# A change to a kernel

A Trainium2 kernel in raw Bass. Each change is traced through the code before it is run; then its result is given, and at the end why.

## The inputs

From the reference program:

~~~python
kernel_name = 'mk_flamingo_gated_d1_seqx_r2_c07e27'
~~~

The reference program's inputs, by name, type and shape:

~~~text
x: float32 [32, 100, 512]
ctx_1024: float32 [32, 722, 512]
g_xattn: float32 [1]
g_ffn: float32 [1]
L0_xattn_wq: float32 [512, 512]
L0_xattn_bq: float32 [512]
L0_xattn_wk: float32 [512, 512]
L0_xattn_bk: float32 [512]
L0_xattn_wv: float32 [512, 512]
L0_xattn_bv: float32 [512]
L0_xattn_wo: float32 [512, 512]
L0_xattn_bo: float32 [512]
L0_ffn_g_info: float32 [12, 2, 512]
L0_ffn_W_qkv: float32 [512, 1536]
L0_ffn_W_proj: float32 [512, 512]
L0_ffn_b_proj: float32 [512]
~~~

## The kernel

This version passes the check below. Parts that the changes do not touch are left out, as marked.

~~~python
from contextlib import ExitStack
import numpy as np
import concourse.bass as bass
from concourse import mybir
F32 = mybir.dt.float32
F32R = mybir.dt.float32r
ALU = mybir.AluOpType
ACT = mybir.ActivationFunctionType
AX = mybir.AxisListType
P = 128
B, S, D = 32, 100, 512
C = 722
H, HD = 16, 32
KT = D // P
HPT = P // HD
REG = 5
ROWS = B * S
# ... lines 18 to 21 left out
class Tally:
    def __init__(self, sem, base=0):
        self.sem, self.base, self.n = sem, base, 0
# ... lines 25 to 27 left out
    def wait(self, engine, back=0):
        engine.wait_ge(self.sem, self.base + (self.n - back))
class Memory:
    def __init__(self, nc, ctx, prefix):
        self.nc, self.ctx, self.prefix = nc, ctx, prefix
    def sb(self, name, shape, dt=F32):
        return self.ctx.enter_context(self.nc.sbuf_tensor(self.prefix + name, shape, dt))
    def ps(self, name, shape):
        return self.ctx.enter_context(self.nc.psum_tensor(self.prefix + name, shape, F32))
    def sem(self, name):
        return self.ctx.enter_context(self.nc.semaphore(self.prefix + name))
# ... lines 39 to 46 left out
def three_products(pe, out, left_hi, left_lo, right_hi, right_lo, first, last):
    pe.matmul(out, left_hi, right_hi, start=first, stop=False)
    pe.matmul(out, left_hi, right_lo, start=False, stop=False)
    return pe.matmul(out, left_lo, right_hi, start=False, stop=last)
class Shared:
# ... lines 52 to 78 stand in the diff
        stats, moments = m.sb("stats", [S, GB, 6]), m.sb("moments", [S, GB, 2])
        std, rstd = m.sb("std", [S, GB]), m.sb("rstd", [S, GB])
        normed = m.sb("normed", [S, GB, D])
# ... lines 82 to 85 left out
        bank = [m.ps(f"bank{i}", [P, 512]) for i in range(8)]
        turned, product = bank[:4], bank[4:]
        loaded, w_split, rows_in = m.sem("loaded"), m.sem("w_split"), m.sem("rows_in")
# ... lines 89 to 91 left out
        xt_hi_ready, xt_lo_ready = m.sem("xt_hi_ready"), m.sem("xt_lo_ready")
# ... lines 93 to 107 stand in the diff
            sp.dma_start(w_raw[:], wq.rearrange("(k p) n -> p k n", p=P)).then_inc(loaded, 16)
            sp.dma_start(bias[:], bq.rearrange("(k p) -> p k", p=P), allow_slow_non_contiguous=True).then_inc(loaded, 16)
            sp.dma_start(ident[:], ident_dram).then_inc(shared.ident_in, 16)
            def load(g):
                sp.wait_ge(normed_ready, g)
                sp.dma_start(rows[:], x_groups[g]).then_inc(rows_in, 16)
# ... lines 114 to 119 left out
            def body(g, odd, *at_the_end):
                if not at_the_end:
# ... lines 122 to 130 stand in the diff
        @block.vector
        def _(dve):
            dve.memset(eps[:], EPS).then_inc(eps_set, 1)
            STEPS = GB + GB + 1
            def normalise(g, follows=True):
                step = Tally(dve_step, g * STEPS)
                dve.wait_ge(rows_in, g * 16 + 16)
# ... lines 138 to 152 left out
            def split_rows(g, odd):
                for k in range(KT):
                    dve.wait_ge(xt_hi_ready, g * KT + k + 1)
                    dve.tensor_tensor(xt_lo[odd][:, k, :], turned[k][:, 0:GS], xt_hi[odd][:, k, :],
                                      ALU.subtract).then_inc(xt_lo_ready, 1)
            def split_queries(g, odd):
                for k in range(KT):
                    dve.wait_ge(q_hi_ready, g * KT + k + 1)
                    dve.scalar_tensor_tensor(q_lo[odd][:, k, :], product[k][:, 0:GS], bias[:, k:k + 1],
                                             q_hi[odd][:, k, :], ALU.add, ALU.subtract).then_inc(q_lo_ready, 1)
            def body(g, odd, more_turns=True, more_rows=True):
                if more_turns:
                    split_rows(g + 1, 1 - odd)
                if more_rows:
                    normalise(g + 2)
                split_queries(g, odd)
            normalise(0, False)
            dve.wait_ge(loaded, 32)
            dve.wait_ge(w_split, 1)
# ... lines 172 to 178 stand in the diff
            def roots(g):
                act.wait_ge(dve_step, g * (2 * GB + 1) + 2 * GB)
                act.activation(std[:], moments[:, :, 1], ACT.Sqrt, bias=eps[0:S, :]).then_inc(act_std, 1)
            def split_rows(g, odd):
                for k in range(KT):
                    act.wait_ge(turned_ready, g * KT + k + 1)
                    act.activation(xt_hi[odd][:, k, :], turned[k][:, 0:GS], ACT.Copy).then_inc(xt_hi_ready, 1)
# ... lines 186 to 192 left out
            def body(g, odd, more_turns=True, more_rows=True):
                if more_turns:
                    split_rows(g + 1, 1 - odd)
                if more_rows:
                    roots(g + 2)
                split_queries(g, odd)
            roots(0)
            act.wait_ge(loaded, 32)
# ... lines 201 to 207 stand in the diff
            def turn(g):
# ... lines 209 to 214 left out
            def project(g, odd, follows):
                pe.wait_ge(xt_lo_ready, g * KT + KT)
                for n in range(KT):
                    if follows:
                        pe.wait_ge(q_lo_ready, (g - 1) * KT + n + 1)
                    for k in range(KT):
                        cols = slice(n * P, (n + 1) * P)
# ... lines 222 to 224 left out
            def body(g, odd, more_turns=True, more_rows=True):
                if more_turns:
                    pe.wait_ge(xt_lo_ready, g * KT + KT)
                    turn(g + 1)
                project(g, odd, not (isinstance(g, int) and g == 0))
            turn(0)
# ... lines 231 to 237 stand in the diff
MAX_HALVES = (slice(0, HALF), slice(C - HALF, C))
STACK = 3 * HD
# ... lines 240 to 246 stand in the diff
def front_plan():
    plan, peaks = [], 0
    parts = [(t, p) for t in range(CT) for p in range(V_PARTS)]
# ... lines 250 to 255 stand in the diff
            if peaks % HPT == 2 and peaks > HPT:
                plan.append(("shift", peaks // HPT - 1, 0))
# ... lines 258 to 299 stand in the diff
        prob = [m.sb(f"prob{i}", [P, CT, S]) for i in range(2)]
        parted = [m.sb(f"parted{i}", [P, CT, 2, S], F32R) for i in range(PR)]
        mixed = m.sb("mixed", [VW, H, S])
        work = [m.ps(f"work{i}", [P, 512]) for i in range(2)]
# ... lines 304 to 311 stand in the diff
        peak_full, peak_done = m.sem("peak_full"), m.sem("peak_done")
        shift_full, shift_done = m.sem("shift_full"), m.sem("shift_done")
        scores_full, exp_hi_done, exp_done = m.sem("scores_full"), m.sem("exp_hi_done"), m.sem("exp_done")
# ... lines 315 to 320 stand in the diff
            heads = slice(half * H // 2, (half + 1) * H // 2)
            for n, part in enumerate((0, 0, 1)):
                src = q_parts[part].rearrange("(h d) n -> d h n", d=HD)[:, heads, bass.ds(b * S, S)]
                engine.dma_start(f32(q_stack[n * HD:(n + 1) * HD, heads, :]), src).then_inc(q_in[half], 16)
        @block.sync
        def _(sp):
            sp.dma_start(neg_ident[:], neg_ident_dram).then_inc(consts_in, 16)
            sp.dma_start(key_bias[:], bk.rearrange("(k p) -> p k", p=P), allow_slow_non_contiguous=True).then_inc(consts_in, 16)
            def stack_keys(n):
                for j in range(HPT):
                    for place, part in enumerate((k_hi, k_lo, k_hi)):
                        sp.dma_start(f32(k_stack[place * HD:(place + 1) * HD, n * HPT + j, 0:C]),
                                     f32(part[n % 2][j * HD:(j + 1) * HD, :])).then_inc(k_in[n], 16)
            def store_mix(b):
                sp.wait_ge(mixed_done, (b + 1) * (H // HG))
                for n in range(2):
                    dst = mix_parts[n].rearrange("(h d) n -> d h n", d=HD)[:, :, bass.ds(b * S, S)]
# ... lines 338 to 380 stand in the diff
                    if kind == "values":
# ... lines 382 to 391 stand in the diff
                            before = (n + 2) % KT
                            times = 0 if b is None else b + 1
                            act.wait_ge(k_in[before], (times + (1 if n >= 2 else 0)) * 16 * 3 * HPT)
                        cols = HALVES[half]
                        ins = act.activation(k_hi[n % 2][:, cols], bank[:, 0:cols.stop - cols.start],
                                             ACT.Identity, bias=key_bias[:, n:n + 1])
                    ins.then_inc(work_hi, 1)
                elif kind == "scores":
                    act.wait_ge(scores_full, b * H + i + 1)
                    logits = pair[i % 2][:, :, 0:CT // 2 * S].rearrange("p a (t s) -> p a t s", s=S)
                    if i >= PR:
                        act.wait_ge(mix_done, b * H + i - PR + 1)
# ... lines 404 to 407 left out
                    act.activation(prob[i % 2][:, :, :].rearrange("p (a t) s -> p a t s", a=2), logits,
# ... lines 409 to 435 stand in the diff
                    if kind == "values":
                        r = c_rows(i)
# ... lines 438 to 449 stand in the diff
                        ins = dve.scalar_tensor_tensor(k_lo[n % 2][:, cols], bank[:, 0:cols.stop - cols.start],
                                                       key_bias[:, n:n + 1], k_hi[n % 2][:, cols],
                                                       ALU.add, ALU.subtract)
                    ins.then_inc(work_lo, 1)
# ... lines 454 to 463 left out
                elif kind == "scores":
                    dve.wait_ge(exp_done, b * H + i + 1)
                    if i >= PR:
                        dve.wait_ge(mix_done, b * H + i - PR + 1)
# ... lines 468 to 470 left out
                elif kind == "mix" and i % HG == HG - 1:
# ... lines 472 to 474 left out
                        dve.wait_ge(stored, b * 48)
# ... lines 476 to 526 stand in the diff
                elif kind == "peak":
# ... lines 528 to 543 left out
                elif kind == "scores":
# ... lines 545 to 547 left out
                        pe.wait_ge(peak_done, b * H + H - 1 + i)
# ... lines 549 to 557 stand in the diff
                    g, at = divmod(i, HG)
                    if i == 0:
                        pe.wait_ge(shift_done, b * KT + KT)
                        pe.wait_ge(work_lo, work_use("values", CT - 1, b)[1] + 1)
                    if at == 0 and g >= 2:
# ... lines 563 to 583 stand in the diff
X1_STEPS = 4
SIM_STEPS = 6
def stage_rows(nc, shared, x, mix_parts, prob_sums, inverses, bv, g_xattn, bo, g_info, w_qkv, x1_dram, qk_parts, values_dram,
               sim_dram):
# ... lines 588 to 594 stand in the diff
        guide, guide_sq = m.sb("guide", [P, D]), m.sb("guide_sq", [P, D])
# ... lines 596 to 611 left out
        qk_hi = [m.sb(f"{name}_hi", [P, KT, P], F32R) for name in ("q", "k")]
        qk_lo = [m.sb(f"{name}_lo", [P, KT, P], F32R) for name in ("q", "k")]
        turned_x, mixed = m.ps("turned_x", [P, KT, P]), m.ps("mixed", [P, D])
# ... lines 615 to 621 stand in the diff
        a_step, a_joined, a_hi, a_lo, a_mixed = m.sem("a_step"), m.sem("a_joined"), m.sem("a_hi"), m.sem("a_lo"), m.sem("a_mixed")
# ... lines 623 to 631 left out
        def _(sp):
            by_row = lambda dram: dram.rearrange("h (a n) -> (h a) n", a=P // H)
# ... lines 634 to 640 stand in the diff
                    sp.dma_start(parts[:, n, :, :], src).then_inc(a_in, 16)
            def load_inverses(t):
                for j in range(HPT):
                    src = inverses.rearrange("(k a) n -> a k n", a=HPT)[j:j + 1, :, bass.ds(t * P, P)]
                    sp.dma_start(parts[j * HD:(j + 1) * HD, 2, :, :], repeated(src, 0, HD)).then_inc(a_in, 16)
            def load_parts(t):
# ... lines 647 to 652 stand in the diff
            sp.dma_start(by_row(inverses), sums[:]).then_inc(inv_stored, 16)
            sp.wait_ge(inv_stored, 16)
            load_inverses(0)
            sp.dma_start(gate[:], row_of(g_xattn, P)).then_inc(consts_in, 16)
            sp.dma_start(gate_bias[:], row_of(bo, P)).then_inc(consts_in, 16)
            sp.dma_start(guide[:], repeated(g_info[0, 0:1, :], 0, P)).then_inc(consts_in, 16)
# ... lines 659 to 685 left out
            def body(t, follows=True, more_parts=True):
                if follows:
                    store_qk(t - 1)
                store_x1(t + 1)
                load_x(t + 2)
                if more_parts:
                    sp.wait_ge(a_joined, t + 3)
                    load_parts(t + 3)
                store_values(t)
# ... lines 695 to 709 left out
        def _(pool):
            pool.wait_ge(consts_in, 64)
# ... lines 712 to 723 left out
            with pool.Fori(1, TILES) as t:
                join_attn(t, True)
# ... lines 726 to 736 stand in the diff
            act.activation(gate[:], gate[:], ACT.Tanh).then_inc(act_setup, 1)
            act.wait_ge(set_up, 2)
            act.activation(guide_norm[:, 1, :], guide_norm[:, 0, :], ACT.Sqrt).then_inc(act_setup, 1)
            def split_attn(t, follows=True):
# ... lines 741 to 743 left out
                act.activation(at_hi[:], attn[:], ACT.Copy).then_inc(a_hi, 1)
# ... lines 745 to 747 left out
            def split_normed(t):
                act.wait_ge(n_turned, t + 1)
                act.activation(nt_hi[:], turned_x[:], ACT.Copy).then_inc(n_hi, 1)
            def queries(t, stored_before):
# ... lines 752 to 755 left out
                act.activation(qkv[:, 0, :], product[0][:], ACT.Copy).then_inc(q_out, 1)
            def keys(t):
                act.wait_ge(kv_full, 2 * t + 1)
                act.activation(qkv[:, 1, :], product[1][:], ACT.Copy).then_inc(kv_out, 1)
            def values(t, stored_before):
# ... lines 761 to 773 left out
            def body(t, before=2, more_attn=True):
                split_normed(t)
                if before:
                    split_qk(t - 1, before > 1)
                root(t + 1)
                queries(t, before > 0)
                if more_attn:
                    split_attn(t + 2)
                query_root(t)
                keys(t)
                values(t, before > 0)
# ... lines 785 to 802 left out
        def _(dve):
            dve.wait_ge(sums_in, 16)
# ... lines 805 to 811 stand in the diff
            by_head = guide[:].rearrange("p (h d) -> p h d", d=HD)
# ... lines 813 to 824 left out
            def split_attn(t):
                dve.wait_ge(a_hi, t + 1)
                dve.tensor_tensor(at_lo[:], attn[:], at_hi[:], ALU.subtract).then_inc(a_lo, 1)
# ... lines 828 to 878 left out
            def body(t, before=2, more_attn=True):
                split_normed(t)
                if before:
                    split_qk(t - 1, before > 1)
                residual(t + 1, True)
                if more_attn:
                    split_attn(t + 2)
                similarity(t, query_sums(t), before > 0)
# ... lines 887 to 937 left out
            def body(t, before=2):
                turn_normed(t)
                if before:
                    turn_qk(t - 1, before > 1)
                mix_attn(t + 1)
                project_all(t, before > 0)
# ... lines 944 to 954 left out
SIDE = REG + 1
QR = S + SIDE
PAIRS = B // 2
QUAD = 4
QUADS = B // QUAD
SCORE_ROWS = STACK + 2
QUERIES_AT = S
TW = QUERIES_AT + S + 2 * SIDE
A_PAIR_LOADS = 10
def stage_self(nc, shared, qk_parts, values_dram, sim_dram, x1_dram, table_dram, g_ffn, w_proj, b_proj, fold_dram,
               out):
    with ExitStack() as ctx:
        m = Memory(nc, ctx, "s_")
        ident = shared.ident
        fold = m.sb("fold", [QR, 2, S])
        raw = m.sb("raw", [P, KT, D])
        w_hi, w_lo = m.sb("w_hi", [P, KT, D], F32R), m.sb("w_lo", [P, KT, D], F32R)
# ... lines 972 to 979 left out
        q_stack = [m.sb(f"q_stack{i}", [SCORE_ROWS, H, 2 * QR], F32R) for i in range(2)]
        k_stack = [m.sb(f"k_stack{i}", [SCORE_ROWS, H, 2 * S], F32R) for i in range(2)]
        unit_column = m.sb("unit_column", [STACK, 1])
        values = [m.sb(f"values{i}", [S, D]) for i in range(2)]
# ... lines 984 to 994 left out
        consts_in, w_in = m.sem("consts_in"), m.sem("w_in")
# ... lines 996 to 1006 left out
        cleared = m.sem("cleared")
        block = ctx.enter_context(nc.Block())
        def all_batches(engine, body):
            for i in range(QUAD):
                body(i, i, i // 2, i, False)
            with engine.Fori(1, QUADS - 1) as u:
                for i in range(QUAD):
                    body(u * QUAD + i, i, u * 2 + i // 2, QUAD, False)
            for i in range(QUAD):
                body(B - QUAD + i, i, (B - QUAD + i) // 2, QUAD, i == QUAD - 1)
# ... lines 1017 to 1057 left out
            def body(b, i, pair, before, last, more_x1=True, more_values=True, more_pairs=True):
                odd = i % 2
                if before:
                    store(b - 1, 1 - odd)
                    if more_x1:
                        load_x1(b + 1, 1 - odd)
                if more_values:
                    sp.wait_ge(mix_full, b + 1)
                    load_values(b + 2, odd)
                if odd == 0 and more_pairs:
                    sp.wait_ge(scored, (b + 2) * HPT)
                    load_pair(b + QUAD, i // 2)
# ... lines 1070 to 1124 left out
            def body(b, i, pair, before, last):
                odd = i % 2
                if not last:
                    exponentials(b + 1, 1 - odd, 0, before > 0)
                    exponentials(b + 1, 1 - odd, 1)
                turn_back(b, 2)
                if not last:
                    exponentials(b + 1, 1 - odd, 2)
                    exponentials(b + 1, 1 - odd, 3)
# ... lines 1134 to 1206 left out
            def body(b, i, pair, before, last):
                odd = i % 2
                turn_back(b, 0)
                if not last:
                    shift_of(b + 1, 0)
                turn_back(b, 1)
                if not last:
                    shift_of(b + 1, 1)
                if before:
                    split_mix(b - 1)
                invert(b, odd)
                if not last:
                    shift_of(b + 1, 2)
                turn_back(b, 3)
                if not last:
                    shift_of(b + 1, 3)
                if before:
                    result(b - 1, 1 - odd, (pair if odd else pair - 1) if before > 2 else None)
                weigh(b)
# ... lines 1226 to 1233 left out
        def _(pe):
# ... lines 1235 to 1258 left out
            def mix(b, n, odd):
                for k in range(KT):
                    cols = slice((k * HPT + n) * HD, (k * HPT + n + 1) * HD)
# ... lines 1262 to 1281 left out
            def body(b, i, pair, before, last, step):
                odd, at = i % 2, (i + 1) % QUAD
                if before:
                    pe.wait_ge(pt_act, b)
                turn_probs(b, 0)
                if not last:
                    score(b + 1, at, 0, step + (i + 1) // QUAD)
                if before:
                    pe.wait_ge(pt_dve, 3 * b)
                turn_probs(b, 1)
                if not last:
                    score(b + 1, at, 1, step)
                if before:
                    fold_mix(b - 1, 1 - odd, before > 1)
                pe.wait_ge(pt_dve, 3 * b + 1)
                pe.wait_ge(v_in[odd], 16 * pair + 16)
                mix(b, 0, odd)
                turn_probs(b, 2)
                if not last:
                    score(b + 1, at, 2, step)
                if before:
                    project(b - 1, 0)
                pe.wait_ge(pt_dve, 3 * b + 2)
                mix(b, 1, odd)
                turn_probs(b, 3)
                if not last:
                    score(b + 1, at, 3, step)
                pe.wait_ge(pt_act, b + 1)
                mix(b, 2, odd)
                if before:
                    project(b - 1, 1)
                pe.wait_ge(pt_dve, 3 * b + 3)
                mix(b, 3, odd)
# ... lines 1315 to 1327 left out
def flamingo_block(nc, x, ctx_1024, g_xattn, g_ffn, wq, bq, wk, bk, wv, bv, wo, bo, g_info, w_qkv, w_proj, b_proj,
                   ident, neg_ident, fold, out):
    q_parts = nc.dram_tensor("q_parts", [2, D, ROWS], F32).ap()
    mix_parts = nc.dram_tensor("mix_parts", [2, D, ROWS], F32).ap()
    prob_sums = nc.dram_tensor("prob_sums", [H, ROWS], F32).ap()
    inverses = nc.dram_tensor("inverses", [H, ROWS], F32).ap()
    x1 = nc.dram_tensor("x1", [ROWS, D], F32).ap()
    qk_parts = nc.dram_tensor("qk_parts", [4, D, ROWS], F32).ap()
    values = nc.dram_tensor("values", [ROWS, D], F32).ap()
    sim = nc.dram_tensor("sim", [ROWS, 1], F32).ap()
    tables = nc.dram_tensor("tables", [B, 2, TW], F32).ap()
# ... lines 1339 to 1346 stand in the diff
                   out.rearrange("b s d -> (b s) d"))
INPUTS = ["x", "ctx_1024", "g_xattn", "g_ffn", "L0_xattn_wq", "L0_xattn_bq", "L0_xattn_wk", "L0_xattn_bk",
          "L0_xattn_wv", "L0_xattn_bv", "L0_xattn_wo", "L0_xattn_bo", "L0_ffn_g_info", "L0_ffn_W_qkv",
          "L0_ffn_W_proj", "L0_ffn_b_proj"]
def kernel(**inputs):
# ... lines 1352 to 1354 left out
    for odd in range(2):
        rows, copies = (0, S) if odd else (SIDE, 0)
        for q in range(S):
            fold[odd, rows + q, q] = 0.5 if q < REG else 1.0
# ... lines 1359 to 1364 stand in the diff
    args = [nc.dram_tensor(f"in_{name}", a.shape, mybir.dt.from_np(a.dtype), kind="ExternalInput").ap()
            for name, a in arrays.items()]
# ... lines 1367 to 1370 left out
~~~

## The check

Each version is built for the chip and then run in the instruction-level simulator with its race detector on. The run must end, and the outputs must be finite and agree with the reference within bounds. A version can fail by a data race, a semaphore race, a deadlock, NaN or inf, wrong values, a read of memory that it has not written, or a refusal by the build. The simulator fills memory that was never written with NaN and refuses most reads of bytes that still belong to an earlier tile.

## Change 1, to the kernel above

~~~diff
--- before.py
+++ after.py
@@ -52,27 +52,30 @@
     def __init__(self, nc, ctx):
         m = Memory(nc, ctx, "e_")
         self.ident = m.sb("ident", [P, P])
-        self.rows = m.sb("rows", [P, CT, D])
-        self.raw_w = [m.sb(f"raw_w{n}", [P, KT, D]) for n in range(2)]
-        self.ident_in, self.rows_in = m.sem("ident_in"), m.sem("rows_in")
-        self.w_in = [m.sem(f"w_in{n}") for n in range(2)]
-    def load_rows(self, engine, context, b):
-        whole = (CT - 1) * P
-        engine.dma_start(self.rows[:, 0:CT - 1, :], context[b, 0:whole, :].rearrange("(t p) d -> p t d", p=P)
-                         ).then_inc(self.rows_in, 16)
-        engine.dma_start(self.rows[0:C_LAST, CT - 1, :], context[b, whole:C, :]).then_inc(self.rows_in, 16)
-    def load_weights(self, engine, weights):
-        for n, w in enumerate(weights):
-            engine.dma_start(self.raw_w[n][:], w.rearrange("(k p) n -> p k n", p=P)).then_inc(self.w_in[n], 16)
+        self.stage = m.sb("stage", [P, KT * C])
+        self.columns = self.stage[:].rearrange("p (k c) -> p k c", k=KT)
+        self.raw_wo = self.stage[:, 0:KT * D].rearrange("p (k n) -> p k n", k=KT)
+        self.ident_in, self.columns_in, self.wo_in = m.sem("ident_in"), m.sem("columns_in"), m.sem("wo_in")
+    def load_columns(self, engine, context, b):
+        engine.dma_start(self.columns, context[b].rearrange("(k p) c -> p k c", p=P)).then_inc(self.columns_in, 16)
+    def load_wo(self, engine, wo):
+        engine.dma_start(self.raw_wo, wo.rearrange("(k p) n -> p k n", p=P)).then_inc(self.wo_in, 16)
+class CrossWeights:
+    def __init__(self, nc, ctx):
+        m = Memory(nc, ctx, "w_")
+        self.hi = [m.sb(f"{name}_hi", [P, KT, D], F32R) for name in ("wk", "wv")]
+        self.lo = [m.sb(f"{name}_lo", [P, KT, D], F32R) for name in ("wk", "wv")]
+        self.hi_done, self.lo_done = m.sem("hi_done"), m.sem("lo_done")
 GB = 4
 GROUPS = B // GB
 GS = GB * S
-def stage_queries(nc, shared, x, wq, bq, ident_dram, q_parts, context, wk, wv):
+def stage_queries(nc, shared, cross_w, x, wq, bq, ident_dram, q_parts, context, wk, wv):
     with ExitStack() as ctx:
         m = Memory(nc, ctx, "q_")
         ident = shared.ident
         w_raw = m.sb("w_raw", [P, KT, D])
         w_hi, w_lo = m.sb("w_hi", [P, KT, D], F32R), m.sb("w_lo", [P, KT, D], F32R)
+        cross_raw = [m.sb(f"{name}_raw", [P, KT, D]) for name in ("wk", "wv")]
         bias = m.sb("bias", [P, KT])
         eps = m.sb("eps", [P, 1])
         rows = m.sb("rows", [S, GB, D])
@@ -93,15 +96,20 @@
         product_ready = m.sem("product_ready")
         q_hi_ready, q_lo_ready = m.sem("q_hi_ready"), m.sem("q_lo_ready")
         stored = [m.sem(f"stored{i}") for i in range(2)]
+        cross_in = [m.sem(f"{name}_in") for name in ("wk", "wv")]
         block = ctx.enter_context(nc.Block())
         x_groups = x.rearrange("(g r) s d -> g s r d", r=GB)
-        def all_groups(engine, body):
+        def all_groups(engine, body, split_cross=None):
             body(0, 0)
+            if split_cross:
+                split_cross(0)
             with engine.Fori(0, (GROUPS - 4) // 2) as u:
                 body(u * 2 + 1, 1)
                 body(u * 2 + 2, 0)
             for g in range(GROUPS - 3, GROUPS):
                 body(g, g % 2, g + 1 < GROUPS, g + 2 < GROUPS)
+                if split_cross and g == GROUPS - 3:
+                    split_cross(1)
         @block.sync
         def _(sp):
             sp.dma_start(rows[:], x_groups[0]).then_inc(rows_in, 16)
@@ -122,9 +130,10 @@
                     load(g + 3)
                 store(g, odd)
             load(1)
-            shared.load_rows(sp, context, 0)
             load(2)
-            shared.load_weights(sp, (wk, wv))
+            for n, w in enumerate((wk, wv)):
+                sp.dma_start(cross_raw[n][:], w.rearrange("(k p) n -> p k n", p=P)).then_inc(cross_in[n], 16)
+            shared.load_columns(sp, context, 0)
             all_groups(sp, body)
             for odd in range(2):
                 sp.wait_ge(stored[odd], 16 * GROUPS)
@@ -172,7 +181,11 @@
             dve.tensor_tensor(w_lo[:], w_raw[:], w_hi[:], ALU.subtract).then_inc(w_split, 1)
             split_rows(0, 0)
             normalise(1)
-            all_groups(dve, body)
+            def split_cross(n):
+                dve.wait_ge(cross_w.hi_done, n + 1)
+                dve.tensor_tensor(cross_w.lo[n][:], cross_raw[n][:], cross_w.hi[n][:], ALU.subtract
+                                  ).then_inc(cross_w.lo_done, 1)
+            all_groups(dve, body, split_cross)
         @block.scalar
         def _(act):
             act.wait_ge(eps_set, 1)
@@ -201,7 +214,10 @@
             act.activation(w_hi[:], w_raw[:], ACT.Copy).then_inc(w_split, 1)
             split_rows(0, 0)
             roots(1)
-            all_groups(act, body)
+            def split_cross(n):
+                act.wait_ge(cross_in[n], 16)
+                act.activation(cross_w.hi[n][:], cross_raw[n][:], ACT.Copy).then_inc(cross_w.hi_done, 1)
+            all_groups(act, body, split_cross)
         @block.tensor
         def _(pe):
             pe.wait_ge(shared.ident_in, 16)
@@ -231,7 +247,6 @@
             pe.wait_ge(w_split, 2)
             all_groups(pe, body)
 CT = -(-C // P)
-CPAD = CT * P
 C_LAST = C - (CT - 1) * P
 HALF = (C // 2 + 1) // 2 * 2
 HALVES = (slice(0, HALF), slice(HALF, C))
@@ -240,7 +255,7 @@
 SROWS = STACK + HPT
 VW = 2 * HD + 2
 HG = 2
-PR = 4
+PR = 3
 V_PARTS, K_PARTS = 4, 2
 V_HELD = 4
 PARTS = {"values": V_PARTS, "keys": K_PARTS}
@@ -250,6 +265,8 @@
     spread = len(parts) - V_HELD
     for n, (t, p) in enumerate(parts[:spread]):
         plan.append(("values", t, p))
+        if p == V_PARTS - 1 and t < KT:
+            plan.append(("split", t, 0))
         while peaks < H and peaks * spread < n * H:
             plan.append(("peak", peaks, 0))
             peaks += 1
@@ -258,42 +275,39 @@
     plan += [("peak", n, 0) for n in range(peaks, H)]
     held = [("values", t, p) for t, p in parts[spread:]]
     return plan + held[:2] + [("scores", 0, 0)] + held[2:]
-WORK = [("turn", t) for t in range(CT)] + [("keys", n) for n in range(2 * KT)]
-FIRST_WORK = [(kind, i, p) for kind, i in WORK for p in range(PARTS.get(kind, 1))]
-WORK_AFTER = (1, 1, 2, 1, 1, 1, 1, 2, 1, 1, 2, 1, 1, 2, 1, 1, 1, 1)
+KEY_WORK = [("keys", n, p) for n in range(2 * KT) for p in range(K_PARTS)]
+WORK_AFTER = (1, 1, 1, 1, 1, 1, 0, 1, 1, 1, 0, 1, 1, 1, 1, 1, 1, 1)
 def batch_plan(with_next):
-    plan = front_plan()
+    plan = [piece for piece in front_plan() if with_next or piece[0] != "split"]
     for h in range(H + 2):
         if 0 < h < H:
             plan.append(("scores", h, 0))
         if with_next:
             at = sum(WORK_AFTER[:h])
-            plan += FIRST_WORK[at:at + WORK_AFTER[h]]
+            plan += KEY_WORK[at:at + WORK_AFTER[h]]
         if h == 1:
             plan.append(("shift", KT - 1, 0))
         if h >= 2:
             plan.append(("mix", h - 2, 0))
     return plan
-A_USES = CT + CT + 2 * KT
-A_FIRST = CT + 2 * KT
+A_USES = CT + 2 * KT
+A_FIRST = 2 * KT
 def work_use(kind, index, b):
     if kind == "values":
         return index, A_FIRST + b * A_USES + index
-    at = WORK.index((kind, index))
-    return (at, at) if b is None else (CT + at, A_FIRST + b * A_USES + CT + at)
-def stage_cross(nc, shared, context, bk, neg_ident_dram, q_parts, mix_parts, prob_sums, next_weights):
+    return (index, index) if b is None else (CT + index, A_FIRST + b * A_USES + CT + index)
+def stage_cross(nc, shared, cross_w, context, bk, neg_ident_dram, q_parts, mix_parts, prob_sums, wo):
     with ExitStack() as ctx:
         m = Memory(nc, ctx, "c_")
-        ident, rows, raw_w = shared.ident, shared.rows, shared.raw_w
-        rows_in, w_in = shared.rows_in, shared.w_in
+        ident, columns, columns_in = shared.ident, shared.columns, shared.columns_in
+        (wk_hi, wv_hi), (wk_lo, wv_lo) = cross_w.hi, cross_w.lo
         neg_ident = m.sb("neg_ident", [HPT, HPT])
-        wk_hi, wk_lo = m.sb("wk_hi", [P, KT, D], F32R), m.sb("wk_lo", [P, KT, D], F32R)
-        wv_hi, wv_lo = m.sb("wv_hi", [P, KT, D], F32R), m.sb("wv_lo", [P, KT, D], F32R)
         key_bias = m.sb("key_bias", [P, KT])
-        ct_hi, ct_lo = m.sb("ct_hi", [P, KT, C], F32R), m.sb("ct_lo", [P, KT, C], F32R)
+        ct_hi = [m.sb(f"ct_hi{i}", [P, KT, C], F32R) for i in range(2)]
+        ct_lo = [m.sb(f"ct_lo{i}", [P, KT, C], F32R) for i in range(2)]
         k_hi = [m.sb(f"k_hi{i}", [P, C], F32R) for i in range(2)]
         k_lo = [m.sb(f"k_lo{i}", [P, C], F32R) for i in range(2)]
-        k_stack = m.sb("k_stack", [SROWS, H, CPAD], F32R)
+        k_stack = m.sb("k_stack", [SROWS, H, C], F32R)
         q_stack = m.sb("q_stack", [SROWS, H, S], F32R)
         v = m.sb("v", [P, CT, H, VW], F32R)
         peak = m.sb("peak", [S, H])
@@ -304,8 +318,9 @@
         pair = [m.ps(f"pair{i}", [P, 2, 512]) for i in range(2)]
         mix = [m.ps(f"mix{i}", [P, 512]) for i in range(2)]
         shift_bank = mix[0][:, HG * 2 * S:HG * 2 * S + S]
-        consts_in, w_hi_done, w_lo_done = m.sem("consts_in"), m.sem("w_hi_done"), m.sem("w_lo_done")
-        cleared = m.sem("cleared")
+        consts_in = m.sem("consts_in")
+        cleared, padded = m.sem("cleared"), m.sem("padded")
+        ct_hi_done, ct_lo_done = m.sem("ct_hi_done"), m.sem("ct_lo_done")
         q_in = [m.sem(f"q_in{half}") for half in range(2)]
         k_in = [m.sem(f"k_in{n}") for n in range(KT)]
         work_full, work_hi, work_lo = m.sem("work_full"), m.sem("work_hi"), m.sem("work_lo")
@@ -315,6 +330,12 @@
         p_lo_done, mix_done = m.sem("p_lo_done"), m.sem("mix_done")
         mixed_done, stored = m.sem("mixed_done"), m.sem("stored")
         block = ctx.enter_context(nc.Block())
+        def all_batches(engine, body):
+            body(0, 0, True, True)
+            with engine.Fori(0, B // 2 - 1) as u:
+                body(u * 2 + 1, 1, True)
+                body(u * 2 + 2, 0, True)
+            body(B - 1, 1, False)
         def c_rows(t):
             return P if t < CT - 1 else C_LAST
         def stack_queries(engine, b, half):
@@ -338,43 +359,60 @@
                     sp.dma_start(dst, mixed[n * HD:(n + 1) * HD, :, :]).then_inc(stored, 16)
                 sp.dma_start(prob_sums.rearrange("(a h) n -> a h n", a=1)[:, :, bass.ds(b * S, S)],
                              mixed[2 * HD:2 * HD + 1, :, :]).then_inc(stored, 16)
-            sp.wait_ge(cleared, 2)
             for half in range(2):
                 stack_queries(sp, 0, half)
+            sp.wait_ge(ct_lo_done, KT)
+            shared.load_columns(sp, context, 1)
             for n in range(KT):
-                sp.wait_ge(work_lo, CT + 2 * n + 2)
+                sp.wait_ge(work_lo, 2 * n + 2)
                 stack_keys(n)
-            with sp.Fori(0, B - 1) as b:
-                sp.wait_ge(work_full, b * A_USES + WORK.index(("turn", CT - 1)) + 1)
-                shared.load_rows(sp, context, b + 1)
+            def body(b, more_columns=True):
+                if more_columns:
+                    sp.wait_ge(ct_lo_done, b * KT + 2 * KT)
+                    shared.load_columns(sp, context, b + 2)
                 for n in range(KT):
                     use = work_use("keys", 2 * n + 1, b)[1]
                     sp.wait_ge(work_lo, use + 1)
                     stack_keys(n)
                 store_mix(b)
-            shared.load_weights(sp, next_weights)
+            with sp.Fori(0, B - 2) as b:
+                body(b)
+            sp.wait_ge(ct_lo_done, B * KT)
+            shared.load_wo(sp, wo)
+            body(B - 2, False)
             store_mix(B - 1)
             sp.wait_ge(stored, 48 * B)
         @block.gpsimd
         def _(pool):
-            fills = [(k_stack[:, :, C:CPAD], 0.0), (k_stack[STACK:SROWS, :, 0:C], 1.0),
-                     (v[:, CT - 1, :, :], 0.0), (v[0:C_LAST, CT - 1, :, 2 * HD:2 * HD + 1], 1.0),
-                     (v[:, 0:CT - 1, :, 2 * HD + 1:VW], 0.0), (v[:, 0:CT - 1, :, 2 * HD:2 * HD + 1], 1.0)]
+            def split_columns(b, odd):
+                for k in range(KT):
+                    pool.wait_ge(ct_hi_done, b * KT + k + 1)
+                    pool.tensor_tensor(ct_lo[odd][:, k, :], columns[:, k, :], ct_hi[odd][:, k, :], ALU.subtract
+                                       ).then_inc(ct_lo_done, 1)
+            split_columns(0, 0)
+            pool.wait_ge(ct_lo_done, KT)
+            fills = [(k_stack[STACK:SROWS, :, :], 1.0), (v[:, :, :, 2 * HD + 1:VW], 0.0),
+                     (v[:, :, :, 2 * HD:2 * HD + 1], 1.0)]
             for n, (part, value) in enumerate(fills):
                 if n:
                     pool.wait_ge(cleared, n)
                 pool.memset(f32(part), value).then_inc(cleared, 1)
+            pool.wait_ge(cleared, 3)
+            with pool.Fori(0, B // 2 - 1) as u:
+                split_columns(u * 2 + 1, 1)
+                split_columns(u * 2 + 2, 0)
+            split_columns(B - 1, 1)
         @block.scalar
         def _(act):
-            def split_weights(n, hi):
-                act.wait_ge(w_in[n], 16)
-                act.activation(hi[:], raw_w[n][:], ACT.Copy).then_inc(w_hi_done, 1)
-            split_weights(0, wk_hi)
             act.wait_ge(consts_in, 32)
-            def emit(kind, i, part, b, with_next=False):
+            def emit(kind, i, part, b, odd, with_next=False):
                 if part < PARTS.get(kind, 1) - 1:
                     return
-                if kind in ("values", "turn", "keys"):
+                if kind == "split":
+                    if i == 0:
+                        act.wait_ge(columns_in, b * 16 + 32)
+                    act.activation(ct_hi[1 - odd][:, i, :], columns[:, i, :], ACT.Copy).then_inc(ct_hi_done, 1)
+                elif kind in ("values", "keys"):
                     local, use = work_use(kind, i, b)
                     bank = work[local % 2]
                     act.wait_ge(work_full, use + 1)
@@ -382,10 +420,6 @@
                         r = c_rows(i)
                         ins = act.activation(v[0:r, i, :, 0:HD],
                                              bank[0:r, :].rearrange("p (h d) -> p h d", d=HD), ACT.Copy)
-                    elif kind == "turn":
-                        r = c_rows(i)
-                        ins = act.activation(ct_hi[:, :, i * P:i * P + r],
-                                             bank[:, 0:KT * r].rearrange("p (k c) -> p k c", k=KT), ACT.Copy)
                     else:
                         n, half = divmod(i, 2)
                         if half == 0 and not (b is None and n < 2):
@@ -409,27 +443,24 @@
                                    ACT.Exp).then_inc(exp_done, 1)
                     if with_next and i % (H // 2) == H // 2 - 1:
                         stack_queries(act, b + 1, i // (H // 2))
-            for kind, i, part in FIRST_WORK:
-                if (kind, i, part) == ("keys", 0, 0):
-                    split_weights(1, wv_hi)
-                emit(kind, i, part, None)
-            act.wait_ge(cleared, 6)
-            with act.Fori(0, B - 1) as b:
-                for kind, i, part in batch_plan(True):
-                    emit(kind, i, part, b, True)
-            for kind, i, part in batch_plan(False):
-                emit(kind, i, part, B - 1)
+            for k in range(KT):
+                emit("split", k, 0, -1, 1)
+            for kind, i, part in KEY_WORK:
+                emit(kind, i, part, None, 1)
+            act.wait_ge(cleared, 3)
+            def body(b, odd, with_next, first=False):
+                for kind, i, part in batch_plan(with_next):
+                    emit(kind, i, part, b, odd, with_next)
+            all_batches(act, body)
         @block.vector
         def _(dve):
-            def split_weights(n, hi, lo):
-                dve.wait_ge(w_hi_done, n + 1)
-                dve.tensor_tensor(lo[:], raw_w[n][:], hi[:], ALU.subtract).then_inc(w_lo_done, 1)
-            split_weights(0, wk_hi, wk_lo)
+            for i in range(2):
+                dve.memset(pair[i][P // 2:P, 1, (CT // 2 - 1) * S:CT // 2 * S], 0.0).then_inc(padded, 1)
             dve.wait_ge(consts_in, 32)
             def emit(kind, i, part, b, stored_before=True):
                 if part < PARTS.get(kind, 1) - 1:
                     return
-                if kind in ("values", "turn", "keys"):
+                if kind in ("values", "keys"):
                     local, use = work_use(kind, i, b)
                     bank = work[local % 2]
                     dve.wait_ge(work_hi, use + 1)
@@ -438,12 +469,6 @@
                         ins = dve.tensor_tensor(v[0:r, i, :, HD:2 * HD],
                                                 bank[0:r, :].rearrange("p (h d) -> p h d", d=HD),
                                                 v[0:r, i, :, 0:HD], ALU.subtract)
-                    elif kind == "turn":
-                        r = c_rows(i)
-                        cols = slice(i * P, i * P + r)
-                        ins = dve.tensor_tensor(ct_lo[:, :, cols],
-                                                bank[:, 0:KT * r].rearrange("p (k c) -> p k c", k=KT),
-                                                ct_hi[:, :, cols], ALU.subtract)
                     else:
                         n, half = divmod(i, 2)
                         cols = HALVES[half]
@@ -476,51 +501,40 @@
                     dve.tensor_reduce(mixed[:, g * HG:(g + 1) * HG, :],
                                       mix[g % 2][0:VW, 0:HG * 2 * S].rearrange("p (h a s) -> p h s a", a=2, s=S),
                                       AX.X, ALU.add).then_inc(mixed_done, 1)
-            for kind, i, part in FIRST_WORK:
-                if (kind, i, part) == ("keys", 0, 0):
-                    split_weights(1, wv_hi, wv_lo)
+            for kind, i, part in KEY_WORK:
                 emit(kind, i, part, None)
-            dve.wait_ge(cleared, 6)
-            for kind, i, part in batch_plan(True):
-                emit(kind, i, part, 0, False)
-            with dve.Fori(1, B - 1) as b:
-                for kind, i, part in batch_plan(True):
-                    emit(kind, i, part, b)
-            for kind, i, part in batch_plan(False):
-                emit(kind, i, part, B - 1)
+            dve.wait_ge(cleared, 3)
+            def body(b, odd, with_next, first=False):
+                for kind, i, part in batch_plan(with_next):
+                    emit(kind, i, part, b, not first)
+            all_batches(dve, body)
         @block.tensor
         def _(pe):
             pe.wait_ge(consts_in, 32)
-            def emit(kind, i, part, b):
-                if kind in ("values", "turn", "keys"):
+            def emit(kind, i, part, b, odd):
+                if kind in ("values", "keys"):
                     local, use = work_use(kind, i, b)
                     bank = work[local % 2]
                     if part == 0 and not (b is None and local < 2):
                         pe.wait_ge(work_lo, use - 1)
                         pe.wait_ge(work_hi, use - 1)
-                    if kind == "turn":
-                        if i == 0:
-                            pe.wait_ge(rows_in, 32 if b is None else b * 32 + 64)
-                        r = c_rows(i)
-                        for k in range(KT):
-                            last = pe.transpose(bank[:, k * r:(k + 1) * r], rows[0:r, i, k * P:(k + 1) * P],
-                                                ident[0:r, 0:r])
-                    elif kind == "keys":
+                    if kind == "keys":
                         n, half = divmod(i, 2)
                         cols = HALVES[half]
-                        if n == 0 and part == 0:
-                            tile_end = -(-cols.stop // P)
-                            pe.wait_ge(work_lo, work_use("turn", tile_end - 1, b)[1] + 1)
+                        of_next = 1 - odd
+                        if i == 0:
+                            after = 0 if b is None else b + 1
+                            pe.wait_ge(ct_lo_done, after * KT + (part + 1) * KT // K_PARTS)
                         for k in range(part * KT // K_PARTS, (part + 1) * KT // K_PARTS):
                             wcols = slice(n * P, (n + 1) * P)
                             last = three_products(pe, bank[:, 0:cols.stop - cols.start], wk_hi[:, k, wcols],
-                                                  wk_lo[:, k, wcols], ct_hi[:, k, cols], ct_lo[:, k, cols],
+                                                  wk_lo[:, k, wcols], ct_hi[of_next][:, k, cols], ct_lo[of_next][:, k, cols],
                                                   k == 0, k == KT - 1)
                     else:
                         r = c_rows(i)
                         cols = slice(i * P, i * P + r)
                         for k in range(part * KT // V_PARTS, (part + 1) * KT // V_PARTS):
-                            last = three_products(pe, bank[0:r, :], ct_hi[:, k, cols], ct_lo[:, k, cols],
+                            last = three_products(pe, bank[0:r, :], ct_hi[odd][:, k, cols], ct_lo[odd][:, k, cols],
                                                   wv_hi[:, k, :], wv_lo[:, k, :], k == 0, k == KT - 1)
                     if part == PARTS.get(kind, 1) - 1:
                         last.then_inc(work_full, 1)
@@ -549,9 +563,9 @@
                     else:
                         pe.wait_ge(exp_done, b * H + i - 1)
                     for t in range(CT):
-                        col = t % (CT // 2) * S
-                        last = pe.matmul(pair[i % 2][:, t // (CT // 2), col:col + S],
-                                         k_stack[:, i, t * P:(t + 1) * P], q_stack[:, i, :],
+                        col, r = t % (CT // 2) * S, c_rows(t)
+                        last = pe.matmul(pair[i % 2][0:r, t // (CT // 2), col:col + S],
+                                         k_stack[:, i, t * P:t * P + r], q_stack[:, i, :],
                                          start=True, stop=True)
                     last.then_inc(scores_full, 1)
                 elif kind == "mix":
@@ -563,21 +577,20 @@
                         pe.wait_ge(mixed_done, b * (H // HG) + g - 1)
                     pe.wait_ge(p_lo_done, b * H + i + 1)
                     for t in range(CT):
-                        last = pe.matmul(mix[g % 2][0:VW, at * 2 * S:(at + 1) * 2 * S], v[:, t, i, :],
-                                         parted[i % PR][:, t, :, :].rearrange("p a s -> p (a s)"),
+                        r = c_rows(t)
+                        last = pe.matmul(mix[g % 2][0:VW, at * 2 * S:(at + 1) * 2 * S], v[0:r, t, i, :],
+                                         parted[i % PR][0:r, t, :, :].rearrange("p a s -> p (a s)"),
                                          start=(t == 0), stop=(t == CT - 1))
                     last.then_inc(mix_done, 1)
-            for kind, i, part in FIRST_WORK:
-                if (kind, i, part) == ("keys", 0, 0):
-                    pe.wait_ge(w_lo_done, 1)
-                emit(kind, i, part, None)
-            pe.wait_ge(w_lo_done, 2)
-            pe.wait_ge(cleared, 6)
-            with pe.Fori(0, B - 1) as b:
-                for kind, i, part in batch_plan(True):
-                    emit(kind, i, part, b)
-            for kind, i, part in batch_plan(False):
-                emit(kind, i, part, B - 1)
+            pe.wait_ge(cross_w.lo_done, 2)
+            for kind, i, part in KEY_WORK:
+                emit(kind, i, part, None, 1)
+            pe.wait_ge(cleared, 3)
+            pe.wait_ge(padded, 2)
+            def body(b, odd, with_next, first=False):
+                for kind, i, part in batch_plan(with_next):
+                    emit(kind, i, part, b, odd)
+            all_batches(pe, body)
 TILES = ROWS // P
 A_LOADS = 2 + HPT
 A_STEPS = 2
@@ -588,7 +601,7 @@
     with ExitStack() as ctx:
         m = Memory(nc, ctx, "r_")
         ident = shared.ident
-        raw = shared.raw_w + [m.sb(f"raw{i}", [P, KT, D]) for i in range(2, 4)]
+        raw = [shared.raw_wo] + [m.sb(f"raw{i}", [P, KT, D])[:] for i in range(1, 4)]
         w_hi = [m.sb(f"w_hi{i}", [P, KT, D], F32R) for i in range(4)]
         w_lo = [m.sb(f"w_lo{i}", [P, KT, D], F32R) for i in range(4)]
         gate, gate_bias = m.sb("gate", [P, 1]), m.sb("gate_bias", [P, D])
@@ -615,7 +628,7 @@
         turned_qk = [m.ps(f"turned_{name}", [P, KT, P]) for name in ("q", "k")]
         product = [m.ps(f"product{i}", [P, D]) for i in range(3)]
         consts_in, w_hi_done, w_lo_done = m.sem("consts_in"), m.sem("w_hi_done"), m.sem("w_lo_done")
-        w_in = [m.sem(f"w_in{i}") for i in range(2, 4)]
+        w_in = [m.sem(f"w_in{i}") for i in range(1, 4)]
         sums_in, sums_done, inv_stored = m.sem("sums_in"), m.sem("sums_done"), m.sem("inv_stored")
         set_up, act_setup, stats_seen = m.sem("set_up"), m.sem("act_setup"), m.sem("stats_seen")
         a_in, x_in = m.sem("a_in"), m.sem("x_in")
@@ -634,7 +647,7 @@
             sp.dma_start(sums[:], by_row(prob_sums)).then_inc(sums_in, 16)
             def load_weights(n):
                 src = w_qkv[:, (n - 1) * D:n * D]
-                sp.dma_start(raw[n][:], src.rearrange("(k p) n -> p k n", p=P)).then_inc(w_in[n - 2], 16)
+                sp.dma_start(raw[n], src.rearrange("(k p) n -> p k n", p=P)).then_inc(w_in[n - 1], 16)
             def load_mix(t):
                 for n in range(2):
                     src = mix_parts[n].rearrange("(k p) n -> p k n", p=P)[:, :, bass.ds(t * P, P)]
@@ -647,6 +660,7 @@
                 load_mix(t)
                 load_inverses(t)
             load_mix(0)
+            load_weights(1)
             sp.dma_start(value_bias[:], bv.rearrange("(k p) -> p k", p=P), allow_slow_non_contiguous=True
                          ).then_inc(consts_in, 16)
             sp.wait_ge(sums_done, 1)
@@ -726,11 +740,8 @@
         @block.scalar
         def _(act):
             def split_weights(n):
-                if n < 2:
-                    act.wait_ge(shared.w_in[n], 32)
-                else:
-                    act.wait_ge(w_in[n - 2], 16)
-                act.activation(w_hi[n][:], raw[n][:], ACT.Copy).then_inc(w_hi_done, 1)
+                act.wait_ge(w_in[n - 1] if n else shared.wo_in, 16)
+                act.activation(w_hi[n][:], raw[n], ACT.Copy).then_inc(w_hi_done, 1)
             split_weights(0)
             split_weights(1)
             act.wait_ge(consts_in, 64)
@@ -805,7 +816,7 @@
             dve.reciprocal(sums[:], sums[:]).then_inc(sums_done, 1)
             def split_weights(n):
                 dve.wait_ge(w_hi_done, n + 1)
-                dve.tensor_tensor(w_lo[n][:], raw[n][:], w_hi[n][:], ALU.subtract).then_inc(w_lo_done, 1)
+                dve.tensor_tensor(w_lo[n][:], raw[n], w_hi[n][:], ALU.subtract).then_inc(w_lo_done, 1)
             split_weights(0)
             split_weights(1)
             dve.wait_ge(consts_in, 64)
@@ -1339,8 +1350,10 @@
     x_rows = x.rearrange("b s d -> (b s) d")
     with ExitStack() as ctx:
         shared = Shared(nc, ctx)
-        stage_queries(nc, shared, x, wq, bq, ident, q_parts, ctx_1024, wk, wv)
-        stage_cross(nc, shared, ctx_1024, bk, neg_ident, q_parts, mix_parts, prob_sums, (wo, w_qkv[:, 0:D]))
+        with ExitStack() as early:
+            cross_w = CrossWeights(nc, early)
+            stage_queries(nc, shared, cross_w, x, wq, bq, ident, q_parts, ctx_1024, wk, wv)
+            stage_cross(nc, shared, cross_w, ctx_1024, bk, neg_ident, q_parts, mix_parts, prob_sums, wo)
         stage_rows(nc, shared, x_rows, mix_parts, prob_sums, inverses, bv, g_xattn, bo, g_info, w_qkv, x1, qk_parts,
                    values, sim)
         stage_self(nc, shared, qk_parts, values, sim, x1, tables, g_ffn, w_proj, b_proj, fold,
@@ -1359,6 +1372,7 @@
         for q in range(REG):
             fold[odd, copies + q, q] = 0.5
     arrays = {name: np.ascontiguousarray(inputs[name]) for name in INPUTS}
+    arrays["ctx_1024"] = np.ascontiguousarray(arrays["ctx_1024"].transpose(0, 2, 1))
     arrays |= {"ident": np.eye(P, dtype=np.float32), "neg_ident": -np.eye(HPT, dtype=np.float32),
                "fold": fold}
     nc = bacc.Bacc("TRN2", target_bir_lowering=False, num_devices=1)
~~~

### Trace

1. Hunks, in order.
- Shared: `rows` and two `raw_w` become one `stage` [P, 2888], viewed as `columns` and `raw_wo`; semaphores `columns_in`, `wo_in`. New `CrossWeights` holds wk/wv hi and lo.
- stage_queries: `cross_raw`, `cross_in`, `split_cross`; the column load of batch 0.
- Plans: `PR` 4 to 3, "turn" pieces gone, "split" pieces added, `WORK_AFTER`, `A_USES`, `A_FIRST`.
- stage_cross: doubled `ct_hi`/`ct_lo`, `k_stack` width C, `padded`, `ct_hi_done`, `ct_lo_done`; the GpSimd engine makes ct_lo; batches run in pairs.
- Scores and mix use `c_rows(t)` rows of the last tile.
- stage_rows: `raw` list, `w_in` for 1..3. The host transposes ctx_1024.

2. Space in stage_cross, bytes per partition: ident 512, stage 11552, cross weights 4*8192 = 32768, ct 4*11552 = 46208, k_hi/k_lo 4*2888 = 11552, k_stack 46208, q_stack 6400, v 6*16*66*4 = 25344, peak 64, prob 4800, parted 3*4800 = 14400, mixed 6400, neg_ident and key_bias 32. The sum is 206240. The Trainium skill (SBUF) gives 224 KiB less 16 KiB of scratch, 212992. It fits with about 6,500 to spare. PSUM is work 2, pair 4, mix 2 banks, as before. In stage_rows the shared part shrinks by 17120 and one 8192 raw tile is added.

3. Column loads. The host array is [B, D, C], so `context[b].rearrange("(k p) c -> p k c", p=P)` matches `columns`. Batch 0 loads in stage_queries (columns_in 16), batch 1 after `sp.wait_ge(ct_lo_done, KT)` (32), batch b+2 after `b * KT + 2 * KT`. At b=0 that is 8, both splits done; at b=29 it is 124 and batch 31 loads. The reader waits for `columns_in` at `b * 16 + 32`: 16 at b=-1, 32 at b=0, 512 at b=30. Loads total 32*16 = 512. Each load is issued only after the last one's bytes were consumed, so no two share the semaphore in flight.

4. Splits. ACT plans: b=-1, then 0..30 (batch 31 filters "split" out), 32*4 = 128. GpSimd: batch 0, u=0..14 giving 1..30, then 31, also 128. Parity: ACT in batch 0 has odd=0 and writes ct_hi[1]; `split_columns(u * 2 + 1, 1)` writes ct_lo[1]. Batch 30, odd 0, writes [1]; the pool does `split_columns(B - 1, 1)`. They agree. The operands are all in SBUF, so GpSimd may read them, and its four instructions write separate k slices.

5. Could a split overwrite ct[1-odd] while values of batch b-1 still read it? "split" 0 stands after `("values", 0, 3)`. ACT has by then passed `act.wait_ge(work_full, use + 1)` for values 0 of batch b. PE matmuls complete in program order (the Trainium skill, TensorE page), so values of b-1 are finished. GpSimd follows through `ct_hi_done`. In the other direction PE waits `after * KT + (part + 1) * KT // K_PARTS`: 2 then 4 at the start, (b+1)*4+2 and +4 later. Closed.

6. Work counts. Initial keys take uses 0..7. Values of batch b take 8+14b+0..5, keys 8+14b+6..13. use minus local is even, so bank parity holds, and `use - 1` means that the bank's last use is drained. Splits do not increment `work_hi`. DVE and PE have `if/elif` ends at "mix", so "split" falls through on them.

7. Does `stack_keys(n)` overwrite k_stack heads still to be scored? WORK_AFTER sums to 16, the number of key pieces. Pieces 0..3 land at h=0,1,2,3; 4,5 at h=4,5; 6,7 at 7,8; 8 at 9; 9,10,11 at 11,12,13; 12..15 at 14..17. Tile 0 is complete at h=3, after scores 3; tile 1 at h=8, after scores 7; tile 2 at h=13, after scores 11; tile 3 at h=17, after scores 15. The SP wait on `work_lo` of key use 2n+1 implies PE passed those scores. The zeros at h=6 and h=10 break nothing.

8. parted with PR=3. Score i at i>=3 waits for mix i-3, issued one turn before scores i on PE, so no cycle. In the next batch, scores 0 writes slot 0, last read by mix 15. Scores 0 sits behind mix 15 on PE, and ACT waits `scores_full`; DVE waits `exp_done`. Ordered.

9. The last tile. C_LAST = 82, and the exponential reads all 128 partitions of tile 5, at pair[:, 1, 200:300]. Rows 82..127 are no longer written by scores. Who writes them? `dve.memset(pair[i][P // 2:P, 1, (CT // 2 - 1) * S:CT // 2 * S], 0.0)` covers 64..127, exactly columns 200:300, fp32, start partition 64. PE waits `padded` 2 before any pair write. The wait on `peak_done` before scores 0 and 1 suggests that peaks use pair; the peak lines are left out. If they write S=100 rows there, rows 82..99 hold plain logits, whose exponential is finite unless one exceeds about 88. The mix does not use those rows: it takes `v[0:r, t, i, :]` and `parted[i % PR][0:r, ...]`. A start flag clears bits, not data (the Trainium skill, PSUM page), so the zeros stay readable. Whether raw logits could overflow is a magnitude question the printed lines do not settle.

10. Fills. GpSimd sets k_stack rows 96..99 over all C and v columns 64 and 65 for every tile. Unwritten v bytes are rows 82..127 of tile 5, columns 0..63, never read now. SP no longer waits on `cleared`: it writes k_stack rows 0..95 and q_stack, disjoint from the fills. ACT, DVE and PE wait for 3, the new count.

11. Progress. ACT splits batch 0 after `consts_in`; GpSimd then fills; PE starts on `cross_w.lo_done` 2. SP in body(b) waits for splits made early in batch b, which need no loads or stores issued later by SP. Before body(30), `sp.wait_ge(ct_lo_done, B * KT)` is 128, reached in batch 30's front, which needs no later SP action. `load_wo` then overwrites `stage` after its last readers. No cycle.

12. stage_queries. GROUPS is 8: split_cross(0) follows group 0, split_cross(1) group 5. ACT waits `cross_in[n]` 16, DVE `hi_done` n+1. The weight DMAs sit on SP after load(2), which needs normalise(1), done before `all_groups`. The cross_raw tiles are consumed before the block ends, and `CrossWeights` outlives both stages.

13. stage_rows. raw[0] waits `shared.wo_in` 16, its only load. `load_weights(1)` is issued without a wait and raises w_in[0], which ACT reads as `w_in[n - 1]`; columns 0:D of w_qkv match the former source. Calls for 2 and 3 are left out, with indices shifted consistently in the helper. DVE's reciprocal precedes its splits, so SP's wait on `sums_done` ends.

14. Forecast: a pass. The riskiest new access is the 128-partition exponential over tile 5 of `pair`, closed by the memset with `pe.wait_ge(padded, 2)` and by the `0:r` operands of mix. Residual risk lies in leftover logits in rows 82..99 and in lines left out.

Verdict before the run: it passes the check (chance of passing: 82 in 100).

### Result

The version passed the check. It also gave the right result on a Trainium2 chip.

## Why change 1 passed

A near version failed with a data race:

~~~text
RaceCondition: Serialization hazard (Pool instruction with Q7 core 6 writing SBUF partitions 96-111 then Pool instruction with Q7 core 0 writing SBUF partitions 96-111): the earlier instruction is Pool instruction #9 and engine Pool is only synchronized with Pool instructions through #4 when the current instruction issues; two Q7 cores both reading, or both writing, the same 16 SBUF partitions at the same time can corrupt data and hang the Pool engine (seen on trn2 hardware). Make the Pool engine wait for the earlier instruction's completion before it issues the current one.
Earlier instruction:
[cut]
~~~

From that version to this one:

~~~diff
--- before.py
+++ after.py
@@ -391,4 +391,5 @@
                                        ).then_inc(ct_lo_done, 1)
             split_columns(0, 0)
+            pool.wait_ge(ct_lo_done, KT)
             fills = [(k_stack[STACK:SROWS, :, :], 1.0), (v[:, :, :, 2 * HD + 1:VW], 0.0),
                      (v[:, :, :, 2 * HD:2 * HD + 1], 1.0)]
@@ -397,4 +398,5 @@
                     pool.wait_ge(cleared, n)
                 pool.memset(f32(part), value).then_inc(cleared, 1)
+            pool.wait_ge(cleared, 3)
             with pool.Fori(0, B // 2 - 1) as u:
                 split_columns(u * 2 + 1, 1)
~~~

The easiest place to break is the GpSimd block, where `split_columns(0, 0)` now runs before the fills. Its four `tensor_tensor` instructions write 128 partitions from start 0, so Q7 core 6 writes partitions 96-111. The first fill is `k_stack[STACK:SROWS, :, :]`, with STACK 96 and SROWS 100. Cores are counted from the operand's start partition, so core 0 writes partitions 96 to 99. The bytes are disjoint, but two cores touch one group of 16 partitions. The message gives the rule: both writing the same 16 partitions at the same time can corrupt data and hang the engine. The Trainium skill's GPSIMD page adds that consecutive Pool instructions are no barrier between cores.

In `split_columns(0, 0)` the waits on `ct_hi_done` order the splits behind ScalarE, not behind earlier Pool work. The line that keeps it right is `pool.wait_ge(ct_lo_done, KT)`: all four increments must arrive before the memset issues. The near version lacked it and failed with core 6 then core 0 on 96-111. Only the first fill puts core 0 on those partitions, and only the splits stand before it, so the pair is a split (#9) and this memset; which of the four splits is not shown, since the text of the instructions is cut. The near version also lacked `pool.wait_ge(cleared, 3)`, but that line stands after the fills: it orders the last memset before the next splits, and both start at partition 0, so it does not bear on this pair. From the first memset to the second, `pool.wait_ge(cleared, n)` gives the same protection. In the earlier kernel the fills had no split in front of them.

The trace in hindsight. The outcome was right, but the place the near version shows to be fragile was not examined. Step 14 rested on step 9's `padded` memset and the `0:r` operands. Step 10 checked fills for bytes and counts only, and step 4 stopped at separate k slices; neither asked which Q7 core serves partition 96 nor cited `pool.wait_ge(ct_lo_done, KT)`. Recounted, steps 2, 3, 4 and 7 hold: 206240 bytes, about 6,500 spare, 128 splits, 16 key pieces and column loads up to 512. Step 9's doubt about raw logits in rows 82 to 99 rested on left-out peak lines; the result settles it for the test's inputs. Step 13 also leaned on left-out calls, which the pass supports.

To carry over. When work is added in front of a Pool instruction whose operand starts at a partition other than the new work's start, map both to Q7 cores and look for a wait on the earlier instruction's completion, even if their bytes are disjoint.
